# A change to a kernel

A Trainium2 kernel in raw Bass. Each change is traced through the code before it is run; then its result is given, and at the end why.

## The inputs

The reference program's inputs, by name, type and shape:

~~~text
x: float32 [32, 256, 256]
adj: float32 [256, 256]
L0_gnn_weight: float32 [256, 256]
L0_gnn_bias: float32 [256]
L0_ffn_weight: float32 [256, 256]
L1_gnn_Wq: float32 [256, 256]
L1_gnn_Wk: float32 [256, 256]
L1_gnn_Wv: float32 [256, 256]
L1_ffn_W: float32 [7, 160, 160]
L1_ffn_b: float32 [7, 160]
~~~

## The kernel

This version passes the check below. Parts that the changes do not touch are left out, as marked.

~~~python
from contextlib import ExitStack
import concourse.bass as bass
from concourse import mybir
from concourse.alu_op_type import AluOpType as ALU
ACT = mybir.ActivationFunctionType
AX = mybir.AxisListType
F32 = mybir.dt.float32
BF16 = mybir.dt.bfloat16
I32 = mybir.dt.int32
F32R = mybir.dt.float32r
PARTS = ("high", "low")
PRODUCTS = ((0, 0), (0, 1), (1, 0))
P = 128
EPS = 1e-5
FP8_MAX = 448.0
AMAX_FLOOR = 1e-12
MAGIC_SHIFT = float(1 << 20)
# ... lines 18 to 29 left out
def mlp_columns(layers, ge):
# ... lines 31 to 34 left out
    at, start = {}, 0
    for name, width in widths.items():
        at[name] = slice(start, start + width)
        start += width
    return at, start
def adj_ffn_kernel(nc, x, adj, adj_turned, gnn_w, gnn_b, ffn_w, wq, wk, wv_turned, mlp, layers, ge, out):
    B, N, D = x.shape
    LAYERS, GE = layers, ge
    NT = N // P
    DT = D // P
    TILES = B * NT
    UB = 2
    UT = UB * NT
    UNITS = B // UB
    UW = UT * D
    BW = NT * D
    REM = GE - P
# ... lines 52 to 56 left out
    SENT = 2
    HALF = SLOTS // 2
# ... lines 59 to 64 left out
    with ExitStack() as ctx:
        def sb(name, shape, dt=F32):
            return ctx.enter_context(nc.sbuf_tensor(name, shape, dt))
        def sem(name):
            return ctx.enter_context(nc.semaphore(name))
        AHEAD = 3
        PIECES = 4
        x_all = sb("x_all", [P, TILES, D])
        xn_all = sb("xn_all", [P, TILES, D])
# ... lines 74 to 80 stand in the diff
        ffn_w_sb = sb("ffn_w_sb", [P, DT, D])
        ffn_wq = sb("ffn_wq", [P, DT, D], BF16)
        qk_w = [sb(f"qk_w_{part}", [P, DT, D], F32R) for part in PARTS]
        wv_t = [sb(f"wv_t_{part}", [P, DT, D], F32R) for part in PARTS]
        at, mlp_width = mlp_columns(LAYERS, GE)
        mlp_sb = sb("mlp_sb", [P, mlp_width])
        w_sq = mlp_sb[:, at["sq"]].rearrange("p (l e) -> p l e", l=HID)
        w_mm, w_rr, w_mr = w_sq[:, :, 0:P], w_sq[:, :, P:2 * P], w_sq[:, :, 2 * P:2 * P + REM]
        w_rm = mlp_sb[:, at["rm"]].rearrange("p (l c e) -> p l c e", l=HID, c=CHUNKS)
        w_in = mlp_sb[:, at["in"]]
        w_in_m = w_in[:, 0:N_POS_USED * P].rearrange("p (a e) -> p a e", a=N_POS_USED)
        w_in_r = w_in[:, N_POS_USED * P:].rearrange("p (a e) -> p a e", a=N_POS_USED)
        w6_m, w6_r = mlp_sb[:, at["out_m"]], mlp_sb[:, at["out_r"]]
        b_main, b_rem, b_out = mlp_sb[:, at["b_main"]], mlp_sb[:, at["b_rem"]], mlp_sb[:, at["b_out"]]
        iota_p = sb("iota_p", [P, P])
        iota_slot = iota_p[:, 0:TILES]
        before = sb("before", [P, P])
# ... lines 98 to 100 left out
        buf_w = sb("buf_w", [P, UW])
        buf_m = sb("buf_m", [P, UW])
        buf_t = sb("buf_t", [P, UW])
        buf_n = sb("buf_n", [P, UW])
# ... lines 105 to 109 left out
        q_rows = sb("q_rows", [P, UT, D], BF16)
        q_t = sb("q_t", [P, UB, DT, N], BF16)
# ... lines 112 to 116 left out
        shift = sb("shift", [P, 4, UT])
        std = sb("std", [P, 4, UT])
        rstd = sb("rstd", [P, 4, UT])
        amax_u = sb("amax_u", [P, UNITS])
        amax_p = sb("amax_p", [P, 2])
        amax = sb("amax", [P, 2])
        fscale = sb("fscale", [P, 2])
        fscale_up = sb("fscale_up", [P, 1])
        finv = sb("finv", [P, 2])
        fout = sb("fout", [P, 1])
        most = sb("most", [P, 1])
        most_i = sb("most_i", [P, 1], I32)
        total_i = sb("total_i", [1, 1], I32)
        found = sb("found", [P, N_POS_USED, SLOTS])
# ... lines 131 to 136 stand in the diff
        y_t = [b[:].rearrange("p (b e n) -> p b e n", b=UB, e=DT) for b in (buf_m, buf_t)]
        wq_sb, wk_sb = (buf_r[:, i * DT * D:(i + 1) * DT * D].rearrange("p (e d) -> p e d", e=DT) for i in (0, 1))
        wv_raw = q_t[:].rearrange("p b e n -> p (b e n)").bitcast(F32)
        xn_b = tiles(buf_n)
        rel_32 = buf_r[:].rearrange("p (b m n) -> p b m n", b=UB, m=NT)
        rel_sq = buf_w[:].rearrange("p (b m n) -> p b m n", b=UB, m=NT)
        hit = adj_t[:, 0, :].rearrange("p (t i) -> p t i", t=UT)
# ... lines 144 to 146 left out
        mask = free[:, 0:2 * TILES].rearrange("p (a t) -> p a t", a=2)
        pos, slot_of, back_sum, result = (free[:, i * TILES:(i + 1) * TILES] for i in (2, 3, 4, 5))
# ... lines 149 to 184 left out
        def unit(buf, k):
            return buf[:, bass.ds(UT * k, UT), :] if not isinstance(k, int) else buf[:, UT * k:UT * (k + 1), :]
        def block_of(rows, j):
            return rows[:, :, bass.ds(SLOTS * j, SLOTS)] if not isinstance(j, int) else rows[:, :, SLOTS * j:SLOTS * (j + 1)]
        def half(buf, k, b):
            t = UT * k + NT * b
            return buf[:, bass.ds(t, NT), :] if not isinstance(k, int) else buf[:, t:t + NT, :]
        def column(buf, k):
            return buf[:, bass.ds(k, 1)] if not isinstance(k, int) else buf[:, k:k + 1]
        def after(k, first=0):
            return k >= first if isinstance(k, int) else True
        x_loaded = [sem("x_loaded_even"), sem("x_loaded_odd")]
        adj_loaded, gnn_loaded, ffn_loaded = sem("adj_loaded"), sem("gnn_loaded"), sem("ffn_loaded")
# ... lines 198 to 205 stand in the diff
        ln_rstd = [sem(f"ln{i}_rstd") for i in range(4)]
        ln_rows = [sem(f"ln{i}_rows") for i in range(4)]
# ... lines 208 to 215 stand in the diff
        q_turned, q_t_ready, ffn_done, x2_added = sem("q_turned"), sem("q_t_ready"), sem("ffn_done"), sem("x2_added")
        xt_turned, xt_moved, qk_done, qk_moved = sem("xt_turned"), sem("xt_moved"), sem("qk_done"), sem("qk_moved")
# ... lines 218 to 221 left out
        sq_ready, ss_done, norm_ready, inv_ready = sem("sq_ready"), sem("ss_done"), sem("norm_ready"), sem("inv_ready")
        att_done, x3_added = sem("att_done"), sem("x3_added")
# ... lines 224 to 230 stand in the diff
        parcels_sent, parcels_in, all_arrived = sem("parcels_sent"), sem("parcels_in"), sem("all_arrived")
        part_turned, part_moved, unpack_step = sem("part_turned"), sem("part_moved"), sem("unpack_step")
# ... lines 233 to 243 left out
        clip_step, all_back, final_step, final_ready = sem("clip_step"), sem("all_back"), sem("final_step"), sem("final_ready")
        def rows_of(w):
# ... lines 246 to 257 stand in the diff
        @block.sync
        def _(sp):
            for par in range(2):
                sp.dma_start(unit(x_all, par), unit(x_rows, par)).then_inc(x_loaded[par], 16)
            sp.dma_start(wv_raw.rearrange("p (e d) -> p e d", e=DT), rows_of(wv_turned)).then_inc(wv_loaded, 16)
# ... lines 263 to 271 left out
            def store(k):
# ... lines 273 to 280 left out
                sp.dma_start(unit(out_rows, k)[:, :, OUTPUT_COL + OUTPUT_W:D],
                             unit(x_all, k)[:, :, OUTPUT_COL + OUTPUT_W:D]).then_inc(base_right, 16)
# ... lines 283 to 290 left out
            sp.wait_ge(base_left, 16 * UNITS)
            sp.wait_ge(base_right, 16 * UNITS)
# ... lines 293 to 306 stand in the diff
            pool.tensor_copy(ident_bf[:], ident[:]).then_inc(consts_ready, 1)
            pool.iota(iota_p[:], [[1, P]], base=1, channel_multiplier=0, allow_small_or_imprecise_dtypes=True)
# ... lines 309 to 312 left out
            pool.iota(iota_up[:], [[1, NIB]], base=1, channel_multiplier=0,
                      allow_small_or_imprecise_dtypes=True).then_inc(consts_ready, 1)
            pool.wait_ge(gnn_loaded, 32)
            def add_bias(k):
                pool.wait_ge(ln_rows[0], k + 1)
# ... lines 318 to 329 stand in the diff
                else:
                    pool.wait_ge(exponent_ready, k)
                pool.tensor_tensor(tiles(buf_w), unit(xn_all, k),
                                   fscale_up[:].unsqueeze(1).to_broadcast([P, UT, D]), ALU.mult).then_inc(scaled_ready, 1)
            def at_least_normal(k):
                pool.wait_ge(exponent_ready, k + 1)
                stand_alone(pool, "pool")
                pool.tensor_scalar(buf_m[:], buf_m[:], LEAST_MAGIC, None, ALU.max).then_inc(magic_ready, 1)
            def rounded(k):
                pool.wait_ge(summed_ready, k + 1)
                if after(k, 1):
                    pool.wait_ge(q_turned, k)
                pool.tensor_tensor(q_rows[:].rearrange("p t d -> p (t d)"), buf_t[:], buf_m[:],
                                   ALU.subtract).then_inc(q_ready, 1)
            def add_rows(k):
                pool.wait_ge(ln_rows[3], k + 1)
                pool.tensor_tensor(unit(x_all, k), unit(x_all, k), unit(xn_all, k), ALU.add).then_inc(base_ready, 1)
            def low_relations(k):
                for b in range(UB):
# ... lines 349 to 351 left out
                    pool.tensor_tensor(rel_t[1][:, b], rel_32[:, b], rel_t[0][:, b].bitcast(F32),
                                       ALU.subtract).then_inc(rel_low, 1)
            at_least_normal(AHEAD - 1)
            rounded(AHEAD - 1)
            def phase_b(k, final=None):
                more = final is None or final + AHEAD < UNITS
                if more:
                    scale_up(k + AHEAD)
# ... lines 360 to 369 left out
                phase_b(k)
            for k in range(UNITS - AHEAD, UNITS):
# ... lines 372 to 379 stand in the diff
            pool.memset(f_rows, 0.0).then_inc(zeroed, 1)
        @block.scalar
        def _(act):
# ... lines 383 to 385 left out
            def root(n, k, src=None):
                act.wait_ge(ln_moments[n], k + 1)
                act.activation(std[:, n], mv[:, :, 1], ACT.Sqrt, bias=eps[:, 0:1]).then_inc(ln_std[n], 1)
            def spread(n, k):
                act.wait_ge(ln_moments[n], k + 1)
                stand_alone(act, "act")
                for i in range(UT):
                    ins = act.activation(xn_all[:, UT * k + i, :], x_all[:, UT * k + i, :], ACT.Square,
                                         bias=nmean[:, i:i + 1], accum_out=squares[:, i:i + 1])
                ins.then_inc(ln_squares[n], 1)
                act.wait_ge(ln_squares[n], k + 1)
                act.activation(std[:, n], squares[:], ACT.Sqrt, scale=1.0 / D, bias=eps[:, 0:1]).then_inc(ln_std[n], 1)
            def scale_rows(n, k):
                act.wait_ge(ln_shift[n], k + 1)
                stand_alone(act, "act")
                for i in range(UT):
                    ins = act.activation(xn_all[:, UT * k + i, :], x_all[:, UT * k + i, :], ACT.Identity,
                                         scale=rstd[:, n, i:i + 1], bias=shift[:, n, i:i + 1])
                ins.then_inc(ln_rows[n], 1)
            act.wait_ge(consts_ready, 1)
            root(0, 0)
            def move_y(k, par, b):
                act.wait_ge(y_done, UB * k + b + 1)
                act.copy(y_t[par][:, b].rearrange("p e n -> p (e n)"), psum[:, Y[b], :]).then_inc(y_moved, 1)
# ... lines 410 to 430 left out
            act.copy(wv_t[0][:].rearrange("p e d -> p (e d)"), wv_raw).then_inc(weights_high, 1)
# ... lines 432 to 434 left out
                phase_a(2 * j + 2, 0)
            for k in range(UNITS - 3, UNITS):
# ... lines 437 to 445 stand in the diff
                act.wait_ge(ln_shift[2], k)
                stand_alone(act, "act")
                for i in range(UT):
                    ins = act.activation(xn_b[:, i, :], x_all[:, UT * k + i, :], ACT.Identity,
                                         scale=rstd[:, 2, i:i + 1], bias=shift[:, 2, i:i + 1])
                ins.then_inc(ln_rows[2], 1)
            def move_q(k):
                act.wait_ge(q_turned, k + 1)
                act.copy(q_t[:].rearrange("p b e n -> p (b e n)"), psum[:, QT, :].bitcast(BF16)).then_inc(q_t_ready, 1)
            def move_xt(k):
                for b in range(UB):
                    act.wait_ge(xt_turned, UB * k + b + 1)
                    act.copy(xn_t[0][:, :, b, :], psum[:, XT[b], :].rearrange("p (e n) -> p e n", e=DT)).then_inc(xt_moved, 1)
            def move_qk(k, e):
                act.wait_ge(qk_done, DT * k + e + 1)
                act.copy(qk_t[0][:, e].rearrange("p b n -> p (b n)"), psum[:, QK[e], :]).then_inc(qk_moved, 1)
            def move_v(k, b):
                act.wait_ge(v_done, UB * k + b + 1)
                act.copy(v_sb[0][:, b].rearrange("p m d -> p (m d)"), psum[:, VB[b], :]).then_inc(v_moved, 1)
            def high_relations(k):
                for b in range(UB):
                    act.wait_ge(rel_masked, UB * k + b + 1)
                    act.copy(rel_t[0][:, b], rel_32[:, b]).then_inc(rel_high, 1)
            def square_relations(k, scaled_later):
                if scaled_later:
                    act.wait_ge(exponent_ready, k + AHEAD + 1)
                for b in range(UB):
                    act.activation(rel_sq[:, b], rel_32[:, b], ACT.Square).then_inc(sq_ready, 1)
# ... lines 474 to 483 stand in the diff
            move_q(1)
            def phase_b(k, final=None):
                nxt = final is None or final + 1 < UNITS
                nxt2 = final is None or final + 2 < UNITS
# ... lines 488 to 494 left out
                if nxt2:
                    move_q(k + 2)
# ... lines 497 to 518 left out
            def high_layer(l):
                act.copy(mm_parts[l % 2][0], w_mm[:, l, :])
                act.copy(rm_parts[l % 2][0], w_rm[:, l]).then_inc(layer_high, 1)
            def mlp_block(j):
# ... lines 523 to 525 left out
                for h in range(2):
                    act.wait_ge(f_turned, 2 * j + h + 1)
                    act.copy(f_t[:, h, :], psum[:, FT[h], :]).then_inc(f_t_ready, 1)
# ... lines 529 to 554 left out
            for h in range(2):
# ... lines 556 to 561 left out
                act.activation(part, part, ACT.Relu, scale=-1.0, bias=ones[:, 0:1]).then_inc(part_onehots, 1)
            move_part(0, 0)
            mlp_block(0)
            act.wait_ge(total_int, 1)
# ... lines 566 to 570 left out
            act.wait_ge(most_int, 1)
# ... lines 572 to 577 left out
        def _(pe):
            pe.wait_ge(adj_loaded, 16)
            pe.wait_ge(gnn_loaded, 32)
            def y_part(k, par):
                pe.wait_ge(ln_rows[0], k + 1)
                for b in range(UB):
                    if after(k, 1):
                        pe.wait_ge(y_moved, UB * (k - 1) + b + 1)
                    for e in range(DT):
                        for m in range(NT):
                            mm = pe.matmul(psum[:, Y[b], e * N:(e + 1) * N],
                                           xn_a[par][:, b * NT + m, e * P:(e + 1) * P], adj_t[:, m, :],
                                           start=m == 0, stop=m == NT - 1)
                    mm.then_inc(y_done, 1)
            def gnn_part(k, par):
                for b in range(UB):
# ... lines 594 to 596 left out
                    for h in range(NT):
                        for e in range(DT):
                            mm = pe.matmul(psum[:, G[b], h * D:(h + 1) * D],
# ... lines 600 to 607 stand in the diff
                    y_part(2 * j + par, par)
                    gnn_part(2 * j + par - 1, 1 - par)
            gnn_part(UNITS - 1, 1)
            pe.wait_ge(att_loaded, 48)
            for i in range(DT):
                for e in range(DT):
# ... lines 614 to 633 stand in the diff
                        pe.wait_ge(xt_low, b + 1)
                    for h in range(NT):
                        for e in range(DT):
                            mm = pe.matmul(psum[:, FFN[b], h * D:(h + 1) * D], q_t[:, b, e, h * P:(h + 1) * P],
                                           ffn_wq[:, e, :], start=e == 0, stop=e == DT - 1)
                    mm.then_inc(ffn_done, 1)
            def turn_x(k, ffn_ahead=1):
                pe.wait_ge(ln_rows[2], k + 1)
                pe.wait_ge(x2_added, UB * (k + ffn_ahead + 1))
                for b in range(UB):
                    for e in range(DT):
                        for m in range(NT):
                            at = (e * NT + m) * P
                            mm = pe.transpose(psum[:, XT[b], at:at + P], xn_b[:, b * NT + m, e * P:(e + 1) * P], ident[:])
                    mm.then_inc(xt_turned, 1)
            def qk(k):
# ... lines 650 to 652 left out
                for o in range(DT):
# ... lines 654 to 656 left out
                    for i, (e, w, x) in enumerate(steps):
                        mm = pe.matmul(psum[:, QK[o], :], qk_w[w][:, e, o * P:(o + 1) * P],
                                       xn_t[x][:, e].rearrange("p b n -> p (b n)"), start=i == 0, stop=i == len(steps) - 1)
                    mm.then_inc(qk_done, 1)
            def values(k, b):
                if after(k, 1):
                    pe.wait_ge(x3_added, UB * (k - 1) + b + 1)
                for m in range(NT):
                    steps = [(e, x, w) for x, w in PRODUCTS for e in range(DT)]
                    for i, (e, x, w) in enumerate(steps):
                        mm = pe.matmul(psum[:, VB[b], m * D:(m + 1) * D], xn_t[x][:, e, b, m * P:(m + 1) * P],
                                       wv_t[w][:, e, :], start=i == 0, stop=i == len(steps) - 1)
                mm.then_inc(v_done, 1)
            def relations(k):
                pe.wait_ge(qk_moved, DT * (k + 1))
                pe.wait_ge(qk_low, DT * (k + 1))
                for b in range(UB):
                    for m in range(NT):
                        steps = [(e, x, q) for x, q in PRODUCTS for e in range(DT)]
                        for i, (e, x, q) in enumerate(steps):
                            mm = pe.matmul(psum[:, REL[b], m * N:(m + 1) * N], xn_t[x][:, e, b, m * P:(m + 1) * P],
                                           qk_t[q][:, e, b, :], start=i == 0, stop=i == len(steps) - 1)
                    mm.then_inc(rel_done, 1)
            def attend(k):
                for b in range(UB):
                    pe.wait_ge(rel_high, UB * k + b + 1)
                    pe.wait_ge(v_low, UB * k + b + 1)
                    for h in range(NT):
                        steps = [(m, r, v) for r, v in PRODUCTS for m in range(NT)]
                        for i, (m, r, v) in enumerate(steps):
                            if h == 0 and r == 1 and m == 0:
                                pe.wait_ge(rel_low, UB * k + b + 1)
                            mm = pe.matmul(psum[:, ATT[b], h * D:(h + 1) * D], rel_t[r][:, b, m, h * P:(h + 1) * P],
                                           v_sb[v][:, b, m, :], start=i == 0, stop=i == len(steps) - 1)
                    mm.then_inc(att_done, 1)
            def sum_squares(k):
# ... lines 693 to 695 left out
                for b in range(UB):
                    for h in range(NT):
                        for m in range(NT):
                            mm = pe.matmul(psum[:, SS, b * NT + h:b * NT + h + 1], rel_sq[:, b, m, h * P:(h + 1) * P],
# ... lines 700 to 731 left out
            def mlp_block(j):
                pe.wait_ge(f_ready, j + 1)
                for h in range(2):
                    for s in range(HALF):
                        mm = pe.transpose(psum[:, FT[h], s * P:(s + 1) * P], f_rows[:, h * HALF + s, :], ident[:])
                    mm.then_inc(f_turned, 1)
                for c in range(CHUNKS):
# ... lines 739 to 742 left out
                    if c == CHUNKS // 2:
                        for r in range(CHUNKS):
                            mm = pe.matmul(psum[REM * r:REM * (r + 1), RB, :], w_in_r[:, r % 2, :], f_t[:, r // 2, :],
                                           start=True, stop=True)
                        mm.then_inc(rem_done, 1)
                for l in range(1, HID + 1):
# ... lines 749 to 776 left out
                    for c in range(CHUNKS):
                        for i, (w, x) in enumerate(PRODUCTS):
                            mm = pe.matmul(psum[:, MAIN[c], :], rm_parts[(l - 1) % 2][w][:, c, :],
                                           hid_r_parts[(l - 1) % 2][x], start=False, stop=i == len(PRODUCTS) - 1)
                        mm.then_inc(main_done[c], 1)
# ... lines 782 to 789 left out
                for s in range(HALF):
                    mm = pe.transpose(psum[:, FT[0], s * P:(s + 1) * P], last_sb[:, s * P:(s + 1) * P], ident[:])
                mm.then_inc(last_turned, 1)
# ... lines 793 to 799 stand in the diff
                    pe.wait_ge(parcels_in, g)
                for i in range(GROUP):
                    if i % (GROUP // 2) == 0:
                        pe.wait_ge(parcels_ready, 2 * g + i // (GROUP // 2) + 1)
                    mm = pe.matmul(psum[:, ARRIVE, 0:SENT * TILES], to_part[:, i, :],
                                   parcels[:, i].rearrange("p f t -> p (f t)"), start=i == 0, stop=i == GROUP - 1)
                mm.then_inc(parcels_sent, 1)
            def turn_part(g):
# ... lines 808 to 811 left out
                for i in range(GROUP):
                    if not after(g, 1) and i % (GROUP // 2) == 0:
                        pe.wait_ge(part_onehots, 1 + i // (GROUP // 2))
                    mm = pe.transpose(psum[:, TURN[i // per], i % per * P:(i % per + 1) * P], to_part[:, i, :], ident[:])
                mm.then_inc(part_turned, 1)
            def send_back(g, which):
# ... lines 818 to 821 left out
                for i in range(GROUP):
                    mm = pe.matmul(psum[:, BACK[i // per], i % per * TILES:(i % per + 1) * TILES],
                                   to_part_t[which][:, i, :], results, start=True, stop=True)
                mm.then_inc(sent_back, 1)
            turn_part(0)
            send(0)
            pe.wait_ge(most_int, 1)
# ... lines 829 to 835 left out
            pe.wait_ge(total_int, 1)
# ... lines 837 to 849 left out
        def _(dve):
# ... lines 851 to 874 left out
            def mean(n, k):
                dve.tensor_scalar(nmean[:], sums[:], -1.0 / D, None, ALU.mult).then_inc(ln_moments[n], 1)
            def scale_and_shift(n, k):
# ... lines 878 to 882 left out
                if n == 2:
                    dve.scalar_tensor_tensor(out=shift[:, n], in0=mv[:, :, 0], scalar=-1.0, in1=rstd[:, n],
                                             op0=ALU.mult, op1=ALU.mult).then_inc(ln_shift[n], 1)
                else:
                    dve.tensor_tensor(shift[:, n], nmean[:], rstd[:, n], ALU.mult).then_inc(ln_shift[n], 1)
            def low(dst, src, high, s=None):
                ins = dve.tensor_tensor(dst, src, high.bitcast(F32), ALU.subtract)
                if s is not None:
                    ins.then_inc(s, 1)
            def exponents(m, w):
                return dve.tensor_scalar(m.bitcast(I32), w.bitcast(I32), EXPONENT_BITS, HALF_BIT,
                                         ALU.bitwise_and, ALU.bitwise_or)
# ... lines 895 to 904 stand in the diff
                dve.wait_ge(wq_step, 2)
                dve.tensor_scalar(fscale[:, 1:2], finv[:, 1:2], FP8_MAX, None, ALU.mult).then_inc(wq_step, 1)
            def weight_exponents():
                dve.wait_ge(wq_step, 3)
                dve.tensor_scalar(wa, w_flat, fscale[:, 1:2], MAGIC_SHIFT, ALU.mult, ALU.mult).then_inc(wq_step, 1)
                dve.wait_ge(wq_step, 4)
                exponents(wb, wa).then_inc(wq_step, 1)
            def weight_rounded():
                dve.wait_ge(wq_step, 5)
                at_least(wb).then_inc(wq_step, 1)
                dve.wait_ge(wq_step, 6)
                dve.scalar_tensor_tensor(out=wa, in0=w_flat, scalar=fscale[:, 1:2], in1=wb,
                                         op0=ALU.mult, op1=ALU.add).then_inc(wq_step, 1)
                dve.wait_ge(wq_step, 7)
                dve.tensor_tensor(ffn_wq[:].rearrange("p e d -> p (e d)"), wa, wb, ALU.subtract).then_inc(ffn_wq_ready, 1)
# ... lines 920 to 937 left out
            def see_amax(k):
                dve.wait_ge(ln_rows[1], k + 1)
                dve.tensor_reduce(column(amax_u, k), unit(xn_all, k).rearrange("p t d -> p (t d)"), AX.X, ALU.max,
                                  apply_absolute_value=True).then_inc(amax_seen, 1)
            def phase_a(k, par, j3, final=None):
                nxt3 = final is None or final + 3 < UNITS
                add_gnn(k)
                if final == UNITS - 1:
                    moments(1, k, nth=0)
                    see_amax(k - 1)
                    normalise(1, k, lambda i: xn_all[:, UT * k + i, :])
                    return
                mean(1, k)
                if nxt3:
# ... lines 952 to 957 stand in the diff
            for k in range(3):
                first_norm(k, k % 2, k // 2)
                first_rows(k, k % 2)
                if k == 1:
# ... lines 962 to 967 stand in the diff
            with dve.Fori(0, UNITS // 2 - 2) as j:
                phase_a(2 * j + 1, 1, j + 2)
                phase_a(2 * j + 2, 0, j + 2)
            for k in range(UNITS - 3, UNITS):
                phase_a(k, k % 2, 0, final=k)
# ... lines 973 to 990 stand in the diff
                if after(k, 1):
                    dve.wait_ge(q_ready, k)
                exponents(buf_m[:], buf_w[:]).then_inc(exponent_ready, 1)
            def add_magic(k):
                dve.wait_ge(magic_ready, k + 1)
# ... lines 996 to 1002 stand in the diff
                at_least(buf_m[:]).then_inc(magic_ready, 1)
            def first_rounded(k):
                add_magic(k)
                dve.wait_ge(summed_ready, k + 1)
# ... lines 1007 to 1015 stand in the diff
                    dve.wait_ge(ffn_done, UB * k + b + 1)
                    dve.scalar_tensor_tensor(out=half(x_all, k, b), in0=psum[:, FFN[b], :].rearrange("p (h d) -> p h d", h=NT),
                                             scalar=fout[:, 0:1], in1=half(x_all, k, b),
                                             op0=ALU.mult, op1=ALU.add).then_inc(x2_added, 1)
                dve.wait_ge(x2_added, UB * (k + 1))
            def mask_relations(k, b):
# ... lines 1022 to 1025 left out
                dve.tensor_tensor(rel_32[:, b], psum[:, REL[b], :].rearrange("p (m n) -> p m n", m=NT), adj_nat[:],
                                  ALU.mult).then_inc(rel_masked, 1)
# ... lines 1028 to 1040 left out
            def hits(k):
# ... lines 1042 to 1044 left out
                dve.scalar_tensor_tensor(
                    out=hit, in0=unit(xn_all, k)[:, :, NIBBLES_COL:NIBBLES_COL + NIBBLES * NIB], scalar=0.5,
                    in1=iota_down[:].unsqueeze(1).to_broadcast([P, UT, NIBBLES * NIB]),
                    op0=ALU.is_gt, op1=ALU.mult).then_inc(hits_ready, 1)
            def first_hits(k):
                dve.wait_ge(hits_ready, k + 1)
                dve.tensor_reduce(unit(code, k), hit.rearrange("p t (g i) -> p t g i", g=NIBBLES),
                                  AX.X, ALU.max).then_inc(codes_ready, 1)
# ... lines 1053 to 1058 left out
            def low_xt(k):
                for b in range(UB):
                    dve.wait_ge(xt_moved, UB * k + b + 1)
                    low(xn_t[1][:, :, b, :], psum[:, XT[b], :].rearrange("p (e n) -> p e n", e=DT), xn_t[0][:, :, b, :], xt_low)
            def low_qk(k, e):
                dve.wait_ge(qk_moved, DT * k + e + 1)
                low(qk_t[1][:, e].rearrange("p b n -> p (b n)"), psum[:, QK[e], :],
                    qk_t[0][:, e].rearrange("p b n -> p (b n)"), qk_low)
            def low_v(k, b):
# ... lines 1068 to 1074 stand in the diff
            dve.wait_ge(weights_high, 2)
            low(qk_w[1][:].rearrange("p e d -> p (e d)"), psum[:, PREP, :], qk_w[0][:].rearrange("p e d -> p (e d)"), weights_low)
            first_rounded(1)
# ... lines 1078 to 1083 left out
            def phase_b(k, final=None):
                nxt = final is None or final + 1 < UNITS
                nxt2 = final is None or final + 2 < UNITS
                more = final is None or final + AHEAD < UNITS
# ... lines 1088 to 1119 left out
            for k in range(UNITS - AHEAD, UNITS):
                phase_b(k, final=k)
            add_att(UNITS - 1)
            moments(3, UNITS - 1, nth=0)
            nibbles(UNITS - 2)
            normalise(3, UNITS - 1, lambda i: xn_all[:, UT * (UNITS - 1) + i, :])
            nibbles(UNITS - 1)
            def xn_col(c):
                return xn_all[:, :, c]
            dve.tensor_scalar(mask[:, 0], xn_col(MUL_COL), 0.5, None, ALU.is_ge).then_inc(mask_step, 1)
            dve.wait_ge(mask_step, 1)
# ... lines 1131 to 1137 stand in the diff
            by_tile = feats[:, 0:NIBBLES, :].rearrange("p f t -> p t f")
            dve.tensor_scalar(by_tile, code, -1.0, float(NIB), ALU.mult, ALU.add).then_inc(feats_step, 1)
            dve.wait_ge(feats_step, 1)
            dve.scalar_tensor_tensor(out=by_tile, in0=code, scalar=0.0, in1=by_tile,
                                     op0=ALU.is_gt, op1=ALU.mult).then_inc(feats_step, 1)
            dve.tensor_copy(sent_of[:, 1, :], xn_col(OPCODE_COL)).then_inc(feats_step, 1)
            dve.wait_ge(feats_step, 2)
            dve.tensor_tensor(by_tile, by_tile, places[:].unsqueeze(1).to_broadcast([P, TILES, NIBBLES]),
                              ALU.mult).then_inc(feats_step, 1)
            dve.wait_ge(feats_step, 4)
            dve.tensor_reduce(sent_of[:, 0, :], by_tile, AX.X, ALU.add).then_inc(feats_step, 1)
            dve.wait_ge(sums_done, 1)
            dve.tensor_copy(total_i[:], psum[0:1, COUNTS, 1:2]).then_inc(total_int, 1)
            dve.tensor_copy(packed[:, 0:1], psum[:, COUNTS, 0:1]).then_inc(place_step, 1)
            dve.tensor_scalar(used, iota_slot, pos[:, TILES - 1:TILES], None, ALU.is_le).then_inc(place_step, 1)
            dve.wait_ge(place_step, 1)
            dve.tensor_scalar(place_i[:, 0], iota_slot, packed[:, 0:1], -1.0, ALU.add, ALU.add).then_inc(place_step, 1)
# ... lines 1155 to 1160 left out
            dve.tensor_scalar(place, place_i, 1.0, None, ALU.add).then_inc(place_step, 1)
            dve.wait_ge(place_step, 6)
            dve.tensor_tensor(place[:, 0], place[:, 0], used, ALU.mult).then_inc(place_step, 1)
# ... lines 1164 to 1171 left out
            def send(g, which):
# ... lines 1173 to 1179 left out
                dve.tensor_tensor(parcels, sel[which].unsqueeze(2).to_broadcast([P, GROUP, SENT, TILES]),
                                  sent_of.unsqueeze(1).to_broadcast([P, GROUP, SENT, TILES]), ALU.mult).then_inc(pick_step, 1)
                dve.wait_ge(pick_step, 3 * g + 2)
                dve.tensor_reduce(sent, parcels, AX.X, ALU.add).then_inc(pick_step, 1)
# ... lines 1184 to 1189 left out
                for h in range(2):
                    some = slice(h * GROUP // 2, (h + 1) * GROUP // 2)
                    shape = [P, GROUP // 2, SENT, TILES]
                    dve.tensor_tensor(parcels[:, some], to_tile[which][:, some].unsqueeze(2).to_broadcast(shape),
                                      sent[:, some].unsqueeze(3).to_broadcast(shape), ALU.mult).then_inc(parcels_ready, 1)
            def take_in(g):
                dve.wait_ge(parcels_sent, g + 1)
                came = psum[:, ARRIVE, 0:SENT * TILES].rearrange("p (f t) -> p f t", f=SENT)
                if after(g, 1):
                    dve.wait_ge(parcels_in, g)
                    dve.tensor_tensor(arrived, came, arrived, ALU.add).then_inc(parcels_in, 1)
                else:
                    dve.tensor_copy(arrived, came).then_inc(parcels_in, 1)
            def low_layer(l, nth):
                dve.wait_ge(layer_high, nth)
# ... lines 1205 to 1212 stand in the diff
            dve.wait_ge(most_int, 1)
            longest = dve.value_load(most_i[0:1, 0:1])
# ... lines 1215 to 1232 left out
            def mlp_block(j):
# ... lines 1234 to 1239 left out
                for l in range(RELUS):
# ... lines 1241 to 1247 left out
                    for c in range(1, CHUNKS, 2):
                        dve.wait_ge(main_done[c], RELUS * j + l + 1)
                        dve.tensor_scalar(hid[c], psum[:, MAIN[c], :], b_main[:, l:l + 1], 0.0,
                                          ALU.add, ALU.max).then_inc(hid_ready[c], 1)
# ... lines 1252 to 1331 left out
def lay_out_mlp(w, b):
# ... lines 1333 to 1336 left out
    at, width = mlp_columns(layers, ge)
# ... lines 1338 to 1340 left out
    turned = w.transpose(2, 0, 1)[:, 1:1 + hid]
# ... lines 1342 to 1379 left out
~~~

## The check

Each version is built for the chip and then run in the instruction-level simulator with its race detector on. The run must end, and the outputs must be finite and agree with the reference within bounds. A version can fail by a data race, a semaphore race, a deadlock, NaN or inf, wrong values, a read of memory that it has not written, or a refusal by the build. The simulator fills memory that was never written with NaN and refuses most reads of bytes that still belong to an earlier tile.

## Change 1, to the kernel above

~~~diff
--- before.py
+++ after.py
@@ -74,7 +74,7 @@
         ident = sb("ident", [P, P])
         ident_bf = sb("ident_bf", [P, P], BF16)
         eps = sb("eps", [P, 1])
-        ones = sb("ones", [P, TILES])
+        ones = sb("ones", [P, P])
         adj_nat = sb("adj_nat", [P, NT, N])
         adj_t = sb("adj_t", [P, NT, N])
         gnn_w_sb = sb("gnn_w_sb", [P, DT, D])
@@ -131,6 +131,7 @@
         packed = sb("packed", [P, SLOTS])
         psum = ctx.enter_context(nc.psum_tensor("psum", [P, 8, 512], F32))
         bias_bc = q_rows[:, 0:2, :].rearrange("p t d -> p (t d)").bitcast(F32)
+        diagonal = q_rows[:, 2:UT, :].rearrange("p t d -> p (t d)").bitcast(F32).rearrange("p (a i) -> p a i", a=2)
         def tiles(buf):
             return buf[:].rearrange("p (t d) -> p t d", d=D)
         xn_a = [tiles(buf_n), tiles(buf_w)]
@@ -198,8 +199,8 @@
         wv_loaded, att_loaded, mlp_loaded = sem("wv_loaded"), sem("att_loaded"), sem("mlp_loaded")
         consts_ready, zeros_ready = sem("consts_ready"), sem("zeros_ready")
         ident_ready = sem("ident_ready")
-        ln_squares = [sem(f"ln{i}_squares") for i in range(4)]
-        ln_shift = [sem(f"ln{i}_shift") for i in range(4)]
+        ln_squares = {i: sem(f"ln{i}_squares") for i in (1, 3)}
+        ln_shift = {i: sem(f"ln{i}_shift") for i in (1, 2, 3)}
         ln_stats = [sem(f"ln{i}_stats") for i in range(4)]
         ln_moments = [sem(f"ln{i}_moments") for i in range(4)]
         ln_std = [sem(f"ln{i}_std") for i in range(4)]
@@ -208,8 +209,11 @@
         y_done, y_moved, gnn_done, bias_added = sem("y_done"), sem("y_moved"), sem("gnn_done"), sem("bias_added")
         x1_added, amax_seen = sem("x1_added"), sem("amax_seen")
         prep_done, prep_moved = sem("prep_done"), sem("prep_moved")
-        amax_parts, amax_ready, scale_step, scales_ready = (
-            sem("amax_parts"), sem("amax_ready"), sem("scale_step"), sem("scales_ready"))
+        amax_parts, amax_spread, amax_all, amax_ready = (
+            sem("amax_parts"), sem("amax_spread"), sem("amax_all"), sem("amax_ready"))
+        scale_step, scales_ready = sem("scale_step"), sem("scales_ready")
+        half_scaled, half_step = sem("half_scaled"), sem("half_step")
+        half_q, half_q_turned, half_q_t = sem("half_q"), sem("half_q_turned"), sem("half_q_t")
         wq_step, ffn_wq_ready = sem("wq_step"), sem("ffn_wq_ready")
         scaled_ready, exponent_ready, magic_ready = sem("scaled_ready"), sem("exponent_ready"), sem("magic_ready")
         summed_ready, q_ready = sem("summed_ready"), sem("q_ready")
@@ -224,7 +228,7 @@
         hits_ready, codes_ready, base_ready = sem("hits_ready"), sem("codes_ready"), sem("base_ready")
         base_left, base_right, output_stored = sem("base_left"), sem("base_right"), sem("output_stored")
         mask_step, feats_step, slots_step = sem("mask_step"), sem("feats_step"), sem("slots_step")
-        counted, most_ready, most_int, total_int = sem("counted"), sem("most_ready"), sem("most_int"), sem("total_int")
+        counted, most_step, most_int, total_int = sem("counted"), sem("most_step"), sem("most_int"), sem("total_int")
         sums_done, place_step, zeroed = sem("sums_done"), sem("place_step"), sem("zeroed")
         part_distance, part_onehots = sem("part_distance"), sem("part_onehots")
         pick_step, onehots, parcels_ready = sem("pick_step"), sem("onehots"), sem("parcels_ready")
@@ -246,12 +250,13 @@
             return w.rearrange("(t p) d -> p t d", p=P)
         waited = {}
         def stand_alone(engine, name):
-            if name not in waited:
-                waited[name] = sem(f"waited_{name}")
-            engine.sem_inc(waited[name], 1)
+            if not waited:
+                waited["waited"] = sem("waited")
+            engine.sem_inc(waited["waited"], 1)
         Y, G = (1, 2), (3, 4)
         QT, QK, FFN, VB, REL, XT, ATT, SS = 0, (1, 2), (3, 4), (5, 6), (1, 2), (3, 4), (5, 6), 7
         PREP = 7
+        AMAX = (6, 5)
         MAIN, RB, LAST, FT = (1, 2, 3, 4), 5, 0, (6, 7)
         COUNTS, ARRIVE, TURN, BACK = 0, 5, (1, 2, 3, 4), (5, 6)
         block = ctx.enter_context(nc.Block())
@@ -293,14 +298,13 @@
             sp.wait_ge(output_stored, 16 * PIECES)
         @block.gpsimd
         def _(pool):
+            pool.memset(eps[:], EPS)
+            pool.memset(ones[:], 1.0).then_inc(consts_ready, 1)
             pool.memset(ident[:], 0.0).then_inc(zeros_ready, 1)
-            pool.wait_ge(zeros_ready, 1)
+            pool.memset(before[:], 1.0).then_inc(zeros_ready, 1)
+            pool.wait_ge(zeros_ready, 2)
             pool.affine_select(out=ident[:], in_=ident[:], compare_op=ALU.not_equal, fill=1.0, base=0,
                                pattern=[[-1, P]], channel_multiplier=1).then_inc(ident_ready, 1)
-            pool.memset(eps[:], EPS)
-            pool.memset(ones[:], 1.0).then_inc(consts_ready, 1)
-            pool.memset(before[:], 1.0).then_inc(zeros_ready, 1)
-            pool.wait_ge(zeros_ready, 2)
             pool.affine_select(out=before[:], in_=before[:], compare_op=ALU.is_gt, fill=0.0, base=0,
                                pattern=[[1, P]], channel_multiplier=-1)
             pool.wait_ge(ident_ready, 1)
@@ -318,12 +322,8 @@
                 pool.tensor_tensor(unit(x_all, k), unit(x_all, k),
                                    bias_bc.unsqueeze(1).to_broadcast([P, UT, D]), ALU.add).then_inc(bias_added, 1)
             add_bias(0)
-            pool.wait_ge(amax_parts, 1)
-            pool.partition_all_reduce(amax[:, 1:2], amax_p[:, 1:2], P, bass.bass_isa.ReduceOp.max).then_inc(amax_ready, 1)
             with pool.Fori(1, UNITS) as k:
                 add_bias(k)
-            pool.wait_ge(amax_parts, 2)
-            pool.partition_all_reduce(amax[:, 0:1], amax_p[:, 0:1], P, bass.bass_isa.ReduceOp.max).then_inc(amax_ready, 1)
             def scale_up(k):
                 if after(k, 4):
                     pool.wait_ge(ss_done, k - 3)
@@ -372,8 +372,6 @@
                 phase_b(k, final=k)
             add_rows(UNITS - 2)
             add_rows(UNITS - 1)
-            pool.wait_ge(counted, 1)
-            pool.partition_all_reduce(most[:], pos[:, TILES - 1:TILES], P, bass.bass_isa.ReduceOp.max).then_inc(most_ready, 1)
             pool.wait_ge(feats_step, 3)
             pool.memset(results, 0.0)
             pool.memset(result, 0.0)
@@ -437,9 +435,13 @@
                 phase_a(k, k % 2, final=k)
             act.wait_ge(prep_done, 1)
             act.copy(qk_w[0][:].rearrange("p e d -> p (e d)"), psum[:, PREP, :]).then_inc(weights_high, 1)
+            def scale_up_halves():
+                act.wait_ge(scales_ready, 1)
+                for b, scaled in ((0, half_scaled), (1, scaled_ready)):
+                    act.activation(buf_w[:, b * BW:(b + 1) * BW], half(xn_all, 0, b).rearrange("p t d -> p (t d)"), ACT.Copy,
+                                   scale=fscale_up[:, 0:1]).then_inc(scaled, 1)
             def scale_up(k):
-                if k:
-                    act.wait_ge(exponent_ready, k)
+                act.wait_ge(exponent_ready, k)
                 act.activation(buf_w[:], unit(xn_all, k).rearrange("p t d -> p (t d)"), ACT.Copy,
                                scale=fscale_up[:, 0:1]).then_inc(scaled_ready, 1)
             def rows_b(k):
@@ -474,10 +476,12 @@
             def root_norm(k):
                 act.wait_ge(ss_done, k + 1)
                 act.activation(std[:, 0], psum[:, SS, 0:UT], ACT.Sqrt).then_inc(norm_ready, 1)
-            act.wait_ge(scales_ready, 1)
-            scale_up(0)
+            scale_up_halves()
             scale_up(1)
-            move_q(0)
+            for b, turned, moved in ((0, half_q_turned, half_q_t), (1, q_turned, q_t_ready)):
+                act.wait_ge(turned, 1)
+                act.copy(q_t[:, b].rearrange("p e n -> p (e n)"),
+                         psum[:, QT, b * BW // 2:(b + 1) * BW // 2].bitcast(BF16)).then_inc(moved, 1)
             scale_up(2)
             root(2, 0)
             move_xt(0)
@@ -600,8 +604,12 @@
                                            y_t[par][:, b, e, h * P:(h + 1) * P], gnn_w_sb[:, e, :],
                                            start=e == 0, stop=e == DT - 1)
                     mm.then_inc(gnn_done, 1)
+            def spread_amax(of, nth):
+                pe.wait_ge(amax_spread, nth)
+                pe.matmul(psum[:, AMAX[of], 0:P], ones[:], diagonal[:, of], start=True, stop=True).then_inc(amax_all, 1)
             y_part(0, 0)
             y_part(1, 1)
+            spread_amax(1, 1)
             gnn_part(0, 0)
             with pe.Fori(1, UNITS // 2) as j:
                 for par in range(2):
@@ -614,20 +622,28 @@
                     mm = pe.matmul(psum[:, PREP, i * D:(i + 1) * D], wq_sb[:, e, i * P:(i + 1) * P], wk_sb[:, e, :],
                                    start=e == 0, stop=e == DT - 1)
             mm.then_inc(prep_done, 1)
+            spread_amax(0, 2)
             def turn_q(k):
-                pe.wait_ge(q_ready, k + 1)
                 if after(k, 1):
+                    pe.wait_ge(q_ready, k + 1)
                     pe.wait_ge(q_t_ready, k)
                 bank = psum[:, QT, :].bitcast(BF16)
                 for b in range(UB):
+                    if not after(k, 1):
+                        pe.wait_ge((half_q, q_ready)[b], 1)
                     for e in range(DT):
                         for m in range(NT):
                             at = ((b * DT + e) * NT + m) * P
                             mm = pe.transpose(bank[:, at:at + P], q_rows[:, b * NT + m, e * P:(e + 1) * P], ident_bf[:])
+                    if not after(k, 1) and b == 0:
+                        mm.then_inc(half_q_turned, 1)
                 mm.then_inc(q_turned, 1)
             def ffn(k):
-                pe.wait_ge(q_t_ready, k + 1)
-                for b in range(UB):
+                if after(k, 1):
+                    pe.wait_ge(q_t_ready, k + 1)
+                for b in range(UB):
+                    if not after(k, 1):
+                        pe.wait_ge((half_q_t, q_t_ready)[b], 1)
                     if after(k, 2):
                         pe.wait_ge(xt_low, UB * (k - 2) + b + 1)
                     elif k == 1:
@@ -793,7 +809,8 @@
             pe.wait_ge(counted, 1)
             counts = pos[:, TILES - 1:TILES]
             pe.matmul(psum[:, COUNTS, 0:1], before[:], counts, start=True, stop=True)
-            pe.matmul(psum[0:TILES, COUNTS, 1:2], ones[:], counts, start=True, stop=True).then_inc(sums_done, 1)
+            pe.matmul(psum[0:TILES, COUNTS, 1:2], ones[:, 0:TILES], counts, start=True, stop=True)
+            pe.matmul(psum[0:1, COUNTS, P:2 * P], counts, ident[:], start=True, stop=True).then_inc(sums_done, 1)
             def send(g):
                 pe.wait_ge(part_onehots, g + 2)
                 if after(g, 1):
@@ -895,10 +912,17 @@
             def at_least(m):
                 return dve.tensor_scalar(m, m, LEAST_MAGIC, None, ALU.max)
             w_flat = ffn_w_sb[:].rearrange("p e d -> p (e d)")
-            wa, wb = buf_n[:, 0:DT * D], buf_n[:, DT * D:2 * DT * D]
+            wa, wb = (half(xn_all, UNITS - 1, b).rearrange("p t d -> p (t d)") for b in range(UB))
+            def spread_out(of, nth):
+                dve.wait_ge(amax_parts, nth)
+                dve.wait_ge(consts_ready, 2)
+                dve.tensor_scalar(diagonal[:, of], ident[:], amax_p[:, of:of + 1], None, ALU.mult).then_inc(amax_spread, 1)
+            def most_of_all(of, nth):
+                dve.wait_ge(amax_all, nth)
+                dve.tensor_reduce(amax[:, of:of + 1], psum[:, AMAX[of], 0:P], AX.X, ALU.max).then_inc(amax_ready, 1)
             def weight_scale():
+                most_of_all(1, 1)
                 dve.wait_ge(amax_ready, 1)
-                dve.wait_ge(consts_ready, 3)
                 dve.tensor_scalar(amax[:, 1:2], amax[:, 1:2], AMAX_FLOOR, None, ALU.max).then_inc(wq_step, 1)
                 dve.wait_ge(wq_step, 1)
                 dve.reciprocal(finv[:, 1:2], amax[:, 1:2]).then_inc(wq_step, 1)
@@ -952,6 +976,11 @@
                     first_norm(k + 3, 1 - par, j3)
                 if after(k, 1):
                     see_amax(k - 1)
+                if final == UNITS - 3:
+                    weight_scale()
+                    weight_exponents()
+                if final == UNITS - 2:
+                    weight_rounded()
                 scale_and_shift(1, k)
                 if nxt3:
                     first_rows(k + 3, 1 - par)
@@ -962,6 +991,7 @@
                     dve.wait_ge(ffn_loaded, 16)
                     dve.tensor_reduce(amax_p[:, 1:2], ffn_w_sb[:].rearrange("p e d -> p (e d)"), AX.X, ALU.max,
                                       apply_absolute_value=True).then_inc(amax_parts, 1)
+                    spread_out(1, 1)
             dve.wait_ge(weights_high, 1)
             low(wv_t[1][:].rearrange("p e d -> p (e d)"), wv_raw, wv_t[0][:].rearrange("p e d -> p (e d)"), weights_low)
             phase_a(0, 0, 1)
@@ -973,18 +1003,19 @@
             see_amax(UNITS - 1)
             dve.wait_ge(amax_seen, UNITS)
             dve.tensor_reduce(amax_p[:, 0:1], amax_u[:], AX.X, ALU.max).then_inc(amax_parts, 1)
-            weight_scale()
+            spread_out(0, 2)
+            most_of_all(0, 2)
             dve.wait_ge(amax_ready, 2)
             dve.tensor_scalar(amax[:, 0:1], amax[:, 0:1], AMAX_FLOOR, None, ALU.max).then_inc(scale_step, 1)
             dve.wait_ge(scale_step, 1)
             dve.reciprocal(finv[:, 0:1], amax[:, 0:1]).then_inc(scale_step, 1)
             dve.wait_ge(scale_step, 2)
-            dve.tensor_scalar(fscale[:, 0:1], finv[:, 0:1], FP8_MAX, None, ALU.mult).then_inc(scale_step, 1)
-            dve.wait_ge(scale_step, 3)
-            dve.tensor_scalar(fscale_up[:], fscale[:, 0:1], MAGIC_SHIFT, None, ALU.mult).then_inc(scales_ready, 1)
+            dve.tensor_scalar(fscale_up[:], finv[:, 0:1], FP8_MAX, MAGIC_SHIFT, ALU.mult, ALU.mult).then_inc(scales_ready, 1)
+            dve.tensor_scalar(fscale[:, 0:1], finv[:, 0:1], FP8_MAX, None, ALU.mult).then_inc(scales_ready, 1)
+            dve.wait_ge(scales_ready, 2)
             dve.wait_ge(wq_step, 3)
             dve.reciprocal(finv[:], fscale[:]).then_inc(scale_step, 1)
-            dve.wait_ge(scale_step, 4)
+            dve.wait_ge(scale_step, 3)
             dve.tensor_tensor(fout[:], finv[:, 0:1], finv[:, 1:2], ALU.mult).then_inc(scale_step, 1)
             def take_exponents(k):
                 dve.wait_ge(scaled_ready, k + 1)
@@ -996,7 +1027,32 @@
                 dve.scalar_tensor_tensor(out=buf_t[:], in0=unit(xn_all, k).rearrange("p t d -> p (t d)"),
                                          scalar=fscale[:, 0:1], in1=buf_m[:],
                                          op0=ALU.mult, op1=ALU.add).then_inc(summed_ready, 1)
-            weight_exponents()
+            def half_of(buf, b):
+                return buf[:, b * BW:(b + 1) * BW]
+            def first_half_rows():
+                dve.wait_ge(half_scaled, 1)
+                exponents(half_of(buf_m, 0), half_of(buf_w, 0)).then_inc(half_step, 1)
+                dve.wait_ge(half_step, 1)
+                at_least(half_of(buf_m, 0)).then_inc(half_step, 1)
+                dve.wait_ge(half_step, 2)
+                dve.scalar_tensor_tensor(out=half_of(buf_t, 0), in0=half(xn_all, 0, 0).rearrange("p t d -> p (t d)"),
+                                         scalar=fscale[:, 0:1], in1=half_of(buf_m, 0),
+                                         op0=ALU.mult, op1=ALU.add).then_inc(half_step, 1)
+                dve.wait_ge(half_step, 3)
+                dve.tensor_tensor(q_rows[:, 0:NT, :].rearrange("p t d -> p (t d)"), half_of(buf_t, 0), half_of(buf_m, 0),
+                                  ALU.subtract).then_inc(half_q, 1)
+            def second_half_rows():
+                dve.wait_ge(scaled_ready, 1)
+                exponents(half_of(buf_m, 1), half_of(buf_w, 1)).then_inc(exponent_ready, 1)
+                dve.wait_ge(exponent_ready, 1)
+                at_least(half_of(buf_m, 1)).then_inc(magic_ready, 1)
+                dve.wait_ge(magic_ready, 1)
+                dve.scalar_tensor_tensor(out=half_of(buf_t, 1), in0=half(xn_all, 0, 1).rearrange("p t d -> p (t d)"),
+                                         scalar=fscale[:, 0:1], in1=half_of(buf_m, 1),
+                                         op0=ALU.mult, op1=ALU.add).then_inc(summed_ready, 1)
+                dve.wait_ge(summed_ready, 1)
+                dve.tensor_tensor(q_rows[:, NT:UT, :].rearrange("p t d -> p (t d)"), half_of(buf_t, 1), half_of(buf_m, 1),
+                                  ALU.subtract).then_inc(q_ready, 1)
             def first_magic(k):
                 take_exponents(k)
                 dve.wait_ge(exponent_ready, k + 1)
@@ -1007,9 +1063,8 @@
                 if k:
                     dve.wait_ge(q_turned, k)
                 dve.tensor_tensor(q_rows[:].rearrange("p t d -> p (t d)"), buf_t[:], buf_m[:], ALU.subtract).then_inc(q_ready, 1)
-            first_magic(0)
-            first_rounded(0)
-            weight_rounded()
+            first_half_rows()
+            second_half_rows()
             first_magic(1)
             def add_ffn(k):
                 for b in range(UB):
@@ -1068,7 +1123,7 @@
                 dve.wait_ge(v_moved, UB * k + b + 1)
                 low(v_sb[1][:, b].rearrange("p m d -> p (m d)"), psum[:, VB[b], :],
                     v_sb[0][:, b].rearrange("p m d -> p (m d)"), v_low)
-            dve.wait_ge(scale_step, 5)
+            dve.wait_ge(scale_step, 4)
             add_ffn(0)
             moments(2, 0)
             normalise(2, 0, lambda i: xn_b[:, i, :])
@@ -1131,7 +1186,7 @@
             dve.scalar_tensor_tensor(out=mask[:, 1], in0=xn_col(MARK_COL), scalar=0.5, in1=mask[:, 0],
                                      op0=ALU.is_ge, op1=ALU.mult).then_inc(mask_step, 1)
             dve.wait_ge(mask_step, 2)
-            dve.tensor_tensor_scan(pos, ones[:], mask[:, 1], 0.0, ALU.mult, ALU.add).then_inc(counted, 1)
+            dve.tensor_tensor_scan(pos, ones[:, 0:TILES], mask[:, 1], 0.0, ALU.mult, ALU.add).then_inc(counted, 1)
             dve.wait_ge(counted, 1)
             dve.tensor_tensor(slot_of, pos, mask[:, 1], ALU.mult).then_inc(slots_step, 1)
             dve.wait_ge(codes_ready, UNITS)
@@ -1205,8 +1260,10 @@
                 low(mm_parts[l % 2][1], w_mm[:, l, :], mm_parts[l % 2][0])
                 low(rm_parts[l % 2][1], w_rm[:, l], rm_parts[l % 2][0], layer_low)
             send(0, 0)
-            dve.wait_ge(most_ready, 1)
-            dve.tensor_copy(most_i[:], most[:]).then_inc(most_int, 1)
+            dve.wait_ge(sums_done, 1)
+            dve.tensor_reduce(most[0:1], psum[0:1, COUNTS, P:2 * P], AX.X, ALU.max).then_inc(most_step, 1)
+            dve.wait_ge(most_step, 1)
+            dve.tensor_copy(most_i[0:1], most[0:1]).then_inc(most_int, 1)
             for l in (0, 1):
                 low_layer(l, l + 1)
             take_in(0)
~~~

### Trace

1. Diff inventory.
- `ones` widens to [P, P].
- `diagonal` aliases tiles 2 and 3 of `q_rows`.
- `ln_squares` and `ln_shift` become dicts.
- New semaphores are `amax_spread`, `amax_all`, `half_scaled`, `half_step`, `half_q`, `half_q_turned` and `half_q_t`. `most_ready` becomes `most_step`.
- `stand_alone` shares one semaphore. `AMAX = (6, 5)` names two banks.
- Pool reorders its memsets and loses three `partition_all_reduce` calls.
- ACT gets `scale_up_halves` and moves `q_t` in two halves.
- PE gets `spread_amax`, a two-part `turn_q(0)` and `ffn(0)`, and a third counts matmul.
- DVE puts `wa`/`wb` in `xn_all`, moves the weight steps into phase A, adds half-row routines, changes the `scale_step` counts, and takes `most` from PSUM.

2. Shapes. `psum[:, FFN[b], :]` splits as NT by D in 512 columns, and `y_t` splits as DT by N. With P=128 this gives D=256, NT=DT=2, UT=4 and BW=512. `bias_bc` takes tiles 0 and 1 of `q_rows`, which is 512 bf16 or 256 fp32. `diagonal` takes tiles 2 and 3, also 256 fp32, as [2, 128]. The two views are disjoint. `ones` grows by under 512 bytes a partition.

3. Pool constants. Both zero-stage memsets increment `zeros_ready`, and the wait is for 2. `ident` is selected, then `ident_ready` is waited on, then the `ident_bf` copy brings `consts_ready` to 2. `spread_out` waits for 2 before it reads `ident`. PE reads `ones` only after `amax_spread`, which follows that wait, so `ones` (count 1) is ordered too. The old DVE wait for 3 is gone. The iotas precede the Pool `add_bias` instructions, and their use in `hits` comes in phase B, after x rows that carry the bias. The exact DVE wait on `bias_added` is in left-out lines.

4. Weight maximum. DVE at k=1 writes `amax_p[:, 1]`, waits for `amax_parts` 1, writes `diagonal[:, 1]`, and raises `amax_spread` to 1. PE waits for it after `y_part(1, 1)`, whose needs are `ln_rows[0]` ≥ 2 and `y_moved`. Neither depends on later DVE work. `ones.T @ diagonal` puts each partition's maximum in column n of every row of bank 5. DVE reduces after `amax_all` 1. Phase A otherwise uses banks 1 to 4, with 7 for PREP, so bank 5 is idle. No cycle appears.

5. Feature maximum. `amax_parts` reaches 2, `diagonal[:, 0]` is written, and `amax_spread` reaches 2. PE reaches `spread_amax(0, 2)` after `prep_done` and writes bank 6. DVE reads it after `amax_all` 2. VB and ATT reuse banks 5 and 6 only downstream of `scales_ready`, hence after both DVE reads. `second_half_rows` overwrites `diagonal` after `amax_all` 2, when both matmuls have ended.

6. Can `wa`/`wb` in unit UNITS-1 of `xn_all` be trampled? `weight_scale` and `weight_exponents` run in `phase_a(UNITS-3)`, and `weight_rounded` in `phase_a(UNITS-2)`. ACT `spread(1, k)` waits for `ln_moments[1]` ≥ k+1, which for the last unit can only come in the last `phase_a`. There `normalise` writes on DVE itself, after those reads. Each half has 512 elements, equal to DT*D. `wq_step` runs 1, 2, 3, 4, 5, 6, 7 with waits 1 to 7 in the same order.

7. Scales. `scale_step` is 1 at the floor and 2 at the reciprocal. `fscale_up` then raises `scales_ready` to 1 and `fscale` raises it to 2. ACT needs 1 and reads only `fscale_up`. The reciprocal of `fscale` waits for 2 and for `wq_step` 3, then gives 3, and `fout` gives 4. The later wait is for 4. Multiplying by 2^20 in the same instruction is exact.

8. Half rows. ACT writes `buf_w` half 0 (`half_scaled` 1), then half 1 (`scaled_ready` 1). DVE steps `half_step` 1, 2, 3, then `half_q` 1. For half 1 it raises `exponent_ready`, `magic_ready`, `summed_ready` and `q_ready` to 1. ACT `scale_up(1)` rewrites `buf_w` after `exponent_ready` 1, when both exponent reads are done. `first_magic(1)` finds `scaled_ready` 2 and `q_ready` 1. The counts continue as `at_least_normal(2)` expects.

9. `turn_q(0)` and the ACT move. PE waits for `half_q`, writes bf16 columns 0 to 511 of bank 0, and increments `half_q_turned`. It then waits for `q_ready` ≥ 1 and writes columns 512 to 1023. ACT waits for `half_q_turned` and reads `psum[:, QT, 0:256]`, fp32 words 0 to 255. Are PE's b=1 writes ordered with this ACT read? The bytes are disjoint, 0 to 1023 against 1024 to 2047, but both lie in the one 2 KiB bank 0 and in all four quadrants.

10. Following the order for step 9: PE's b=1 depends on `q_ready` 1, from DVE's last half subtract. That chain leads back to `scaled_ready` 1, raised before the ACT copy is issued. The copy's own increment `half_q_t` is waited on only in `ffn(0)`, after all of `turn_q(0)`. So no semaphore orders the read with the second four transposes. The Trainium skill's PSUM page states that a TensorE write and a ScalarE read of the same bank and quadrant at once raise a collision, even at disjoint columns. Guarding must therefore be by bank and quadrant.

11. Does timing keep them apart? After `exponent_ready` 1, ACT runs `scale_up(1)` over 1024 elements, about 1.1 us, then the 256-column copy, about 0.5 us. DVE meanwhile runs three half-size instructions, roughly 1.7 us in all. The ends fall close together, and nothing enforces the gap. Other printed per-half handovers (Y, G, XT, FFN, VB) use one bank per half. This one alone shares a bank.

12. `ffn(0)` waits for `half_q_t` for b=0 and `q_t_ready` for b=1. `turn_q(1)` waits for `q_ready` 2 and `q_t_ready` 1. No deadlock.

13. Counts. `counts` as a [P, 1] stationary with `ident` gives [1, 128] in columns 128 to 255 of bank 0, clear of columns 0 and 1. `start=True` clears bits, not data. `sums_done` is on the last matmul. DVE reduces row 0, waits for `most_step`, and writes `most_i[0:1]`, and `value_load` reads that row. PE waits for `most_int` before going on to the MLP, so bank 0 is not reused early.

14. Shared `waited`: several engines increment it and no printed line waits on it, so no wait can be met wrongly. Dropped keys 0 and 2 of `ln_squares`, and 0 of `ln_shift`, have no printed use. Phase lines are left out.

15. Weighing. Scales, weights, counts and semaphore totals close. The one open place is bank 0 in `turn_q(0)`: ACT's read of half 0 and PE's write of half 1 have no order. A checker that guards PSUM by bank reports it. One that compares bytes, or only actual simultaneity, might let it through. The forecast is a PSUM bank conflict, with real doubt.

Verdict before the run: it fails with a data race (chance of passing: 47 in 100).

### Result

The version failed with a data race.

~~~text
PsumBankConflict: PSUM bank conflict (core 0): PE WRITE(psum) and the earlier Activation READ(psum) both use PSUM bank 0, partitions 0-31, and nothing orders them: the earlier instruction is Activation instruction #193 and engine PE is only synchronized with Activation instructions through #191.
Prior Instruction I-557 : ACT TensorCopy wait:S[half_q_turned]>=1 out=[dt.bfloat16@q_t_set:[[1024, 128], [1, 512]]] in=[dt.bfloat16@psum_set:[[8192, 128], [1, 512]]]  update:S[half_q_t]++1
Current Instruction I-1302 :  PE Matmult wait:S[q_ready]>=1 out=[dt.bfloat16@psum_set+512:[[8192, 128], [1, 128]]] in=[dt.bfloat16@ident_bf_set:[[128, 128], [1, 128]], dt.bfloat16@q_rows_set+512:[[1024, 128], [1, 128]]] start_tensor_calc=True stop_tensor_calc=True is_transpose=True tile_size=(128, 128) tile_position=(0, 0) 
~~~

## Trying a fix

Steps 9 and 10 found it: PE I-1302, writing from column 512 after `q_ready`, is unordered with Activation I-557, whose read raises `half_q_t`, in bank 0. PE is synchronized through #191, not #193. The `b == 1` transposes must wait for that count.

~~~diff
--- before.py
+++ after.py
@@ -632,4 +632,6 @@
                     if not after(k, 1):
                         pe.wait_ge((half_q, q_ready)[b], 1)
+                        if b == 1:
+                            pe.wait_ge(half_q_t, 1)
                     for e in range(DT):
                         for m in range(NT):
~~~

The wait puts ACT's read of the first half before PE's write of the second. That read needs only `half_q_turned`, raised after the `b == 0` transposes, and `scale_up(1)`, which needs `exponent_ready` 1, so no cycle forms. No count changes, and the wait in `ffn(0)` still holds. What remains is a later fault that this one hid, such as in the counts or in left-out lines; that risk is moderate. Chance of passing: 83 in 100.

The patched version passed the check.

The run confirms the wait under the simulator's check; the patched version was not run on a chip. The patch cures the fault: the read in bank 0 ends before the second half is written. It gives up the overlap of the first `q_t` copy with the `b == 1` transposes. Giving half 1 a bank of its own would keep that overlap. For b=0, `ffn(0)`'s wait is now already met on PE.

## Why change 1 failed

The deciding rule is that PSUM accesses by two engines are kept apart by bank and quadrant, not by bytes. The Trainium skill's PSUM page states it for a TensorE write against a ScalarE read.

Before the change, `move_q(0)` read the bank after `q_turned`, raised by the last transpose of both halves, and `turn_q(1)` waited for `q_t_ready`.

On a chip, where the two overlap in time, that page gives a `PSUM_COLLISION` and mostly wrong data for the reader. Whether they overlap was not run.

The trace in hindsight. The forecast before the run was right, and steps 9 and 10 decided it.

Step 11 is false in "the 256-column copy, about 0.5 us": 256 fp32 words are read as 512 bf16 elements, as the message's `[1, 512]` shows. By the ScalarE page's 186 ns + 0.833·N that is about 0.61 us. Its conclusion that nothing enforces the gap stands.

The result settles step 15's doubt whether a checker "that compares bytes, or only actual simultaneity" might pass it: this one compares banks and ordering. The patched version passes with the scales, weights and counts unchanged, which supports the closings on them. Steps 3 and 14 left the `bias_added` wait and the phase lines open as unprinted.

To carry over. When one PSUM hand-over between two engines is split into halves that share a bank and a quadrant, check that the producer's write of the second half and the consumer's read of the first are ordered, whichever comes first. A wait on the second half's input data does not by itself order them, and disjoint columns do not excuse it.
